# Conditioned mixture-of-experts block with shared expert, adapters and gated FFN

A Trainium2 kernel in raw Bass, and a series of changes to it. Each change is traced through the code, then its result is given.

The kernel takes 4096 tokens in 8 groups of 512 and runs one hand-written instruction stream per engine, with SP and Pool issuing most of the DMAs. A shared expert passes over the groups in three chunks each: PE multiplies split high and low operands into PSUM, ACT applies Silu and makes the high halves, and DVE forms products and low halves and adds the result into `xres`. Pool scatters token rows and zero pads into 72 slot tiles in DRAM, which SP loads back in 36 pairs for the routed experts; their outputs are stored, gathered and combined, and then pass through adapters and a gated FP8 FFN. Order between engines, and reuse of a PSUM bank or SBUF buffer across them, rests on semaphore counts, most of them computed from the group, chunk or pair index. `add_shared` reads banks 6 and 7, `routed_T` writes banks 2 and 3, and `routed_down` writes banks 5 and 6.

## The inputs

The reference program's inputs, by name, type and shape:

~~~text
x: float32 [128, 32, 256]
itok_B_0_7: int32 [128]
fside_8xS_0: float32 [8, 32]
itok_B_0_6: int32 [128]
L0_cond_weights: float32 [8, 32, 32]
L0_ffn_gate_w: float32 [8, 256]
L0_ffn_w1: float32 [8, 176, 256]
L0_ffn_w2: float32 [8, 256, 176]
L0_ffn_w3: float32 [8, 176, 256]
L0_ffn_sw1: float32 [352, 256]
L0_ffn_sw2: float32 [256, 352]
L0_ffn_sw3: float32 [352, 256]
L1_cond_W: float32 [256, 256]
L1_cond_A: float32 [8, 16, 256]
L1_cond_Bm: float32 [8, 256, 16]
L1_cond_scalings: float32 [8]
L1_ffn_w_gating: float32 [2, 256, 1024]
L1_ffn_w_linear: float32 [1024, 256]
~~~

## The kernel

This version passes the check below. Parts that the changes do not touch are left out, as marked.

~~~python
from contextlib import ExitStack
import numpy as np
import concourse.bass as bass
from concourse import mybir
F32 = mybir.dt.float32
F32R = mybir.dt.float32r
BF16 = mybir.dt.bfloat16
F8 = mybir.dt.float8e4
I32 = mybir.dt.int32
ALU = mybir.AluOpType
ACT = mybir.ActivationFunctionType
AX = mybir.AxisListType
P = 128
BATCH, CH, D = 128, 32, 256
TOK = BATCH * CH
TILES = TOK // P
GT = 4
GTOK = GT * P
GROUPS = TILES // GT
BPT = P // CH
E, INNER = 8, 176
SHARED = 2 * INNER
HALF = INNER // 2
SC = 118
SCH = [(0, SC), (SC, SC), (2 * SC, SHARED - 2 * SC)]
KC = D // P
HID = 1024
HC = HID // P
SLOT_TILES = 2 * TILES + E
PAIRS = SLOT_TILES // 2
WORDS = SLOT_TILES // 8
SHIFT = 15
W_STEPS = PAIRS // 2 - 2
TAIL = 2 * TILES
TROW = 34
C_ID, C_LOW, C_BLK, C_CH, C_N16, C_PART, C_DESC, C_EXCL, C_J = 0, 128, 256, 260, 261, 262, 264, 272, 336
C_PACK = C_J + SLOT_TILES
C_DUMP = C_PACK + SLOT_TILES
C_COLS = C_DUMP + E
FP8_MAX = 240.0
COND = ((0, 1), (2, 3))
def adaln_ffn(nc, subjects, adapters, consts, table, x, gate, sw13, sw2, rw13, rw2, l1w, scal, wgate, wlin, out, slots_in, slots_out):
# ... lines 43 to 48 left out
    with ctx:
        base = [(nc.sbuf_base + 63) // 64 * 64]
        def at(name, shape, dt, place=None):
            place = base if place is None else place
            size = int(np.prod(shape[1:])) * mybir.dt.size(dt)
            t = nc.alloc_sbuf_tensor_at(name, shape, dt, offset=place[0])
            place[0] += (size + 63) // 64 * 64
            return t
        def sem(name):
            return ctx.enter_context(nc.semaphore(name))
        def psum(name, shape, dt=F32):
            return ctx.enter_context(nc.psum_tensor(name, shape, dt))
# ... lines 61 to 124 left out
        def hidden(name, place):
            return (at("sil" + name, [SC, 2, GTOK], F32, place), at("hsf" + name, [SC, 2, GTOK], F32, place),
                    at("hsh" + name, [SC, 3, GTOK], F32R, place), at("hsl" + name, [SC, 3, GTOK], F32R, place))
# ... lines 128 to 183 left out
        act8 = at("act8", [P, HC, GTOK], F8, q)
        ob = at("ob", [P, GT, D], BF16, q)
        fin = at("fin", [P, 2, GT, D], F32, q)
        assert q[0] <= after_routed
        bank = [psum(f"bank{i}", [P, 512]) for i in range(8)]
        S = {}
        def s(name):
            if name not in S:
                S[name] = sem(name)
            return S[name]
        for name in ("ids_in subj_in const_in gate_in sw_in rows_ready zeroed c_link c_prep rowi_ready bd_ready "
                     "cond_done xt_ready T_done xtT_ready logit_psum logit_kept "
                     "padded m_sub m_exp r_ob r_rank r_link r_slots r_pads r_expert sw_hi sw_split scattered "
                     "xs_in xs_T xs_hi xs_split g_done u_done sil_ready h_ready hh_ready hs_split z_done z_added "
                     "rw_in rw_hi rw_split "
                     "xr_T xr_hi xr_split up_done silr_ready hr_ready hr_T hr_hi hr_split y_done y_kept "
                     "l1_in l1_hi l1_ready y_stored "
                     "comb_a comb_done xm_T xm_hi xm_split xa_done xa_m xa_hi xa_split H_done h8_ready "
                     "gate_done up2_done gel_ready ff1_ready act_ready act8_ready down_done ob_ready fin_ready last0 last1").split():
            s(name)
        x_in = [sem(f"x_in{g}") for g in range(GROUPS)]
        w_in = [sem(f"w_in{g}") for g in range(GROUPS)]
        xt_kept = [sem(f"xt_kept{k}") for k in range(2)]
        xg_in = [sem(f"xg_in{k}") for k in range(2)]
        y_out = [sem(f"y_out{k}") for k in range(2)]
# ... lines 209 to 214 left out
        def _(sp):
# ... lines 216 to 225 left out
            def keep_xt(i, k):
                sp.wait_ge(s("xt_ready"), i * GT + GT)
                sp.dma_start(xt[:, bass.ds(i * GT, GT), :], xtr[:, k]).then_inc(xt_kept[k], 16)
            with sp.Fori(0, GROUPS // 2 - 1) as half:
                for k in range(2):
                    keep_xt(half * 2 + k, k)
            sp.wait_ge(xt_kept[0], 16 * (GROUPS // 2 - 1))
            sp.dma_start(xs[:, :, :], xt[:, 0:GT, :]).then_inc(s("xs_in"), 16)
            for k in range(2):
                keep_xt(GROUPS - 2 + k, k)
            for k in range(2):
                sp.wait_ge(xt_kept[k], 16 * GROUPS // 2)
            sp.dma_start(w13raw[:, :, :].rearrange("p a f -> p (a f)"), rw13.rearrange("p a f -> p (a f)")).then_inc(s("rw_in"), 16)
            sp.dma_start(w2raw[:, :, :].rearrange("p a f -> p (a f)"), rw2.rearrange("p a f -> p (a f)")).then_inc(s("rw_in"), 16)
            with sp.Fori(1, GROUPS) as i:
                sp.wait_ge(s("xs_T"), i)
                sp.dma_start(xs[:, :, :], xt[:, bass.ds(i * GT, GT), :]).then_inc(s("xs_in"), 16)
            sp.wait_ge(s("scattered"), 16 * (2 * TILES + E - 2))
            sp.wait_ge(s("xs_in"), 16 * GROUPS)
            sp.dma_start(xg[:, 0], sin_t[0]).then_inc(xg_in[0], 16)
            sp.dma_start(xg[:, 1], sin_t[1]).then_inc(xg_in[1], 16)
            sp.dma_start(l1st[:, :, :], l1w).then_inc(s("l1_in"), 16)
            sp.wait_ge(s("padded"), 16 * 2)
            for k in range(2):
                sp.wait_ge(s("xr_T"), k + 1)
                sp.dma_start(xg[:, k], sin_t[k + 2]).then_inc(xg_in[k], 16)
            with sp.Fori(1, PAIRS // 2 - 1) as half:
                i = half * 2
                for k in range(2):
                    sp.wait_ge(s("xr_T"), i + k + 1)
                    sp.dma_start(xg[:, k], sin_t[bass.ds(i + k + 2, 1)].rearrange("a p j f -> p (a j) f")).then_inc(xg_in[k], 16)
                    sp.wait_ge(s("y_kept"), i + k - 1)
                    sp.dma_start(sout_t[bass.ds(i + k - 2, 1)].rearrange("a p j f -> p (a j) f"), yr[:, k].rearrange("p (j f) -> p j f", j=2)).then_inc(y_out[k], 16)
                for st, src, cols in ((wgst, wgate, KC * 2 * HID // W_STEPS), (wlst, wlin, HC * D // W_STEPS)):
                    sp.dma_start(st[:, bass.ds(half * cols - cols, cols)], src[:, bass.ds(half * cols - cols, cols)]
# ... lines 261 to 266 left out
            sp.sem_inc(s("y_stored"), 1)
            with sp.Fori(0, GROUPS // 2 - 1) as half:
                i = half * 2
                for k in range(2):
# ... lines 271 to 280 left out
        def _(pool):
            pool.memset(onesc[:, :], 1.0).then_inc(s("c_prep"), 1)
            pool.memset(onesb[:, :], 1.0).then_inc(s("c_prep"), 1)
            pool.memset(zero[:, :], 0.0).then_inc(s("c_prep"), 1)
            pool.wait_ge(s("rowi_ready"), 1)
            for g in range(GROUPS):
                for t in range(g * GT, (g + 1) * GT):
                    pool.indirect_dma_start(out=wrow[:, t, :], out_offset=None, in_=table,
                                            in_offset=bass.IndirectOffsetOnAxis(rowi[:, t:t + 1], 0)).then_inc(w_in[g], 16)
                if g >= 1:
                    pool.wait_ge(w_in[g - 1], 16 * GT)
# ... lines 292 to 296 left out
            pool.wait_ge(s("c_prep"), 3)
            pool.dma_start(tail, zero[:, :].unsqueeze(1).broadcast_to([P, SLOT_TILES - TAIL, D])).then_inc(s("zeroed"), 16)
            pool.wait_ge(s("r_slots"), 1)
            pool.wait_ge(s("zeroed"), 16)
            for k in range(2):
                pool.wait_ge(xt_kept[k], 16 * GROUPS // 2)
            for t in range(TILES):
                for k in range(2):
                    pool.indirect_dma_start(out=slots_in, out_offset=bass.IndirectOffsetOnAxis(slot[:, k, t:t + 1], 0),
                                            in_=xt[:, t, :], in_offset=None).then_inc(s("scattered"), 16)
            pool.wait_ge(s("r_pads"), 1)
            for e in range(E):
                pool.indirect_dma_start(out=slots_in, out_offset=bass.IndirectOffsetOnAxis(padi[:, e:e + 1], 0),
                                        in_=zero[:, :], in_offset=None).then_inc(s("scattered" if e < E - 2 else "padded"), 16)
            pool.wait_ge(s("y_stored"), 1)
            def gather(g):
                if g >= 2:
                    pool.wait_ge(s("comb_done"), (g - 1) * GT)
                for j in range(GT):
                    for k, buf in enumerate((ga, gb)):
                        pool.indirect_dma_start(out=buf[:, g % 2, j, :], out_offset=None, in_=slots_out,
                                                in_offset=bass.IndirectOffsetOnAxis(slot[:, k, g * GT + j:g * GT + j + 1], 0)
                                                ).then_inc(yg_in[g % 2] if g else first_in[j], 16)
            def final(g):
                for h in range(2):
                    pool.wait_ge(s("ob_ready"), g * 2 + h + 1)
                    if h == 0 and g >= 2:
                        pool.wait_ge(o_out[g % 2], 16 * (g // 2))
                    pool.tensor_tensor(fin[:, g % 2, 2 * h:2 * h + 2, :].rearrange("p a b -> p (a b)"),
# ... lines 326 to 336 left out
        def _(act):
# ... lines 338 to 352 left out
            act.activation(sw13h[:, :, :].rearrange("p a b -> p (a b)"), swst[:, :], ACT.Copy)
            act.activation(sw2h[:, :, :].rearrange("p a b -> p (a b)"), sw2st[:, :], ACT.Copy).then_inc(s("sw_hi"), 1)
            with act.Fori(1, GROUPS // 2) as half:
                for k in range(2):
                    conditioned(half * 2 + k, k)
            def shared_x_hi(i, first=False):
                act.wait_ge(s("xs_T"), i + 1)
                if not first:
                    act.wait_ge(s("u_done"), i * 3)
                for c in range(KC):
                    act.activation(xsh[:, c, :], bank[4 + c][:, :], ACT.Copy).then_inc(s("xs_hi"), 1)
            def shared_act(i, buffers=hidden_s, first=False):
                sil, hsf, hsh, _ = buffers
                for c, (_, rows) in enumerate(SCH):
                    b = c % 2
                    act.wait_ge(s("g_done"), i * 3 + c + 1)
                    if c >= 2:
                        act.wait_ge(s("h_ready"), i * 3 + c - 1)
                    act.activation(sil[0:rows, b, :], bank[b][0:rows, :], ACT.Silu).then_inc(s("sil_ready"), 1)
                    act.wait_ge(s("h_ready"), i * 3 + c + 1)
                    if c == 0 and not first:
                        act.wait_ge(s("z_done"), i * 2)
                    act.activation(hsh[0:rows, c, :], hsf[0:rows, b, :], ACT.Copy).then_inc(s("hh_ready"), 1)
            def routed_weight_hi(i):
                act.wait_ge(s("rw_in"), 32)
                act.activation(w13h[:, bass.ds(i, 1), :].rearrange("p a f -> p (a f)"),
                               w13raw[:, bass.ds(i, 1), :].rearrange("p a f -> p (a f)"), ACT.Copy)
                act.activation(w2h[:, bass.ds(i, 1), :].rearrange("p a f -> p (a f)"),
                               w2raw[:, bass.ds(i, 1), :].rearrange("p a f -> p (a f)"), ACT.Copy
                               ).then_inc(s("rw_hi"), 1)
            shared_x_hi(0, True)
            act.wait_ge(s("m_sub"), 1)
            act.activation(r2[:, :, :], r1[:, :, :], ACT.Exp).then_inc(s("m_exp"), 1)
            for k in range(2):
                act.wait_ge(xt_kept[k], 16 * GROUPS // 2)
            shared_act(0, first=True)
            shared_x_hi(1)
            routed_weight_hi(0)
            with act.Fori(1, GROUPS - 1) as i:
                shared_act(i)
                shared_x_hi(i + 1)
                routed_weight_hi(i)
            routed_weight_hi(GROUPS - 1)
            def routed_x_hi(i, k):
                act.wait_ge(s("xr_T"), i + 1)
                act.activation(xgh[:, k, :], bank[2 + k][:, :], ACT.Copy).then_inc(s("xr_hi"), 1)
            def routed_silu(i):
                for j in range(2):
                    act.wait_ge(s("up_done"), 2 * i + j + 1)
                    act.activation(silr[:, j, :], bank[j][:, 0:INNER], ACT.Silu).then_inc(s("silr_ready"), 1)
            def routed_h_hi(i):
                act.wait_ge(s("hr_T"), i + 1)
                act.activation(hrh[:, :], bank[4][0:HALF, :], ACT.Copy).then_inc(s("hr_hi"), 1)
            def routed_y(i, k, first=False):
                act.wait_ge(s("y_done"), i + 1)
                if not first:
                    act.wait_ge(y_out[k], i * 8 - 8 * k)
                act.activation(yr[:, k, :], bank[5 + k][:, :], ACT.Copy).then_inc(s("y_kept"), 1)
            act.wait_ge(s("scattered"), 16 * (2 * TILES + E - 2))
            routed_x_hi(0, 0)
            routed_x_hi(1, 1)
            routed_silu(0)
            def routed(i, k, first=False):
                routed_h_hi(i - 1)
                routed_x_hi(i + 1, k)
                routed_silu(i)
                routed_y(i - 1, k, first)
            routed(1, 0, True)
            routed(2, 1, True)
            with act.Fori(1, PAIRS // 2 - 1) as half:
                for k in range(2):
                    routed(half * 2 + 1 + k, k)
# ... lines 425 to 434 left out
            def x_hi(g, first=False):
                act.wait_ge(s("xm_T"), g + 1)
                if not first:
                    act.wait_ge(s("H_done"), g * 2)
                for c in range(KC):
                    act.activation(xmh[:, c, :], bank[4 + c][:, :], ACT.Copy).then_inc(s("xm_hi"), 1)
            def xa_hi(g):
                act.wait_ge(s("xa_m"), g + 1)
                act.activation(xah[:, :], xaf[:, :], ACT.Copy).then_inc(s("xa_hi"), 1)
# ... lines 444 to 451 left out
            def down_out(g, h, first=False):
                act.wait_ge(s("down_done"), g * 2 + h + 1)
                if not first:
                    act.wait_ge(s("fin_ready"), g * 2 - 1 + h)
                act.activation(ob[:, 2 * h:2 * h + 2, :].rearrange("p a b -> p (a b)"), bank[6 + h][:, :],
                               ACT.Copy).then_inc(s("ob_ready"), 1)
            def ffn(g, first=False, last=False):
                for c in range(HC):
                    gelu(g, c, first)
                    if c == 5 and not last:
                        x_hi(g + 1)
                if not last:
# ... lines 464 to 468 left out
            ffn(0, first=True)
            with act.Fori(1, GROUPS - 1) as g:
                ffn(g)
            ffn(GROUPS - 1, last=True)
        @block.vector
        def _(dve):
            def stand(g, col):
                if not isinstance(g, int):
                    dve.tensor_copy(spare[:, col:col + 1], cst[:, 0:1])
            links = [0]
            def link(ins):
                links[0] += 1
                ins.then_inc(s("c_link"), 1)
                dve.wait_ge(s("c_link"), links[0])
# ... lines 483 to 506 left out
            def keep_logits(i, bk=5):
                dve.wait_ge(s("logit_psum"), i + 1)
                dve.tensor_copy(logit[:, bass.ds(i * GT, GT), :].rearrange("p a b -> p (a b)"),
                                bank[bk][:, 0:GT * E]).then_inc(s("logit_kept"), 1)
            def keep_xT_logits(i, bk=5):
                keep_xT(i)
                keep_logits(i - 1, bk)
# ... lines 514 to 520 left out
            dve.wait_ge(s("sw_in"), 32)
            dve.wait_ge(s("sw_hi"), 1)
            dve.tensor_tensor(sw13l[:, :, :].rearrange("p a b -> p (a b)"), swst[:, :],
                              sw13h[:, :, :].bitcast(F32).rearrange("p a b -> p (a b)"), ALU.subtract)
            dve.tensor_tensor(sw2l[:, :, :].rearrange("p a b -> p (a b)"), sw2st[:, :],
                              sw2h[:, :, :].bitcast(F32).rearrange("p a b -> p (a b)"), ALU.subtract).then_inc(s("sw_split"), 1)
            with dve.Fori(1, GROUPS - 2) as i:
                block_diagonal(i + 2)
                keep_xT_logits(i)
            for i in range(GROUPS - 2, GROUPS):
                keep_xT_logits(i, 1)
            def shared_x_lo(i):
                for c in range(KC):
                    dve.wait_ge(s("xs_hi"), i * KC + c + 1)
                    dve.tensor_tensor(xsl[:, c, :], bank[4 + c][:, :], xsh[:, c, :].bitcast(F32),
                                      ALU.subtract).then_inc(s("xs_split"), 1)
            def shared_mul(i, chunks=range(3), buffers=hidden_s):
                sil, hsf, hsh, hsl = buffers
                for c in chunks:
                    rows, b = SCH[c][1], c % 2
                    dve.wait_ge(s("sil_ready"), i * 3 + c + 1)
                    dve.wait_ge(s("u_done"), i * 3 + c + 1)
                    dve.tensor_tensor(hsf[0:rows, b, :], sil[0:rows, b, :], bank[2 + b][0:rows, :],
                                      ALU.mult).then_inc(s("h_ready"), 1)
                    dve.wait_ge(s("hh_ready"), i * 3 + c + 1)
                    dve.tensor_tensor(hsl[0:rows, c, :], hsf[0:rows, b, :], hsh[0:rows, c, :].bitcast(F32),
                                      ALU.subtract).then_inc(s("hs_split"), 1)
            def add_shared(i):
                for h in range(2):
                    dve.wait_ge(s("z_done"), i * 2 + h + 1)
                    rows = xres[:, bass.ds(i * GT + 2 * h, 2), :].rearrange("p a b -> p (a b)")
                    dve.tensor_tensor(rows, rows, bank[6 + h][:, :], ALU.add).then_inc(s("z_added"), 1)
            def routed_weight_lo(i):
                dve.wait_ge(s("rw_hi"), i + 1)
                for raw, hi, lo in ((w13raw, w13h, w13l), (w2raw, w2h, w2l)):
                    ins = dve.tensor_tensor(lo[:, bass.ds(i, 1), :].rearrange("p a f -> p (a f)"),
                                            raw[:, bass.ds(i, 1), :].rearrange("p a f -> p (a f)"),
                                            hi[:, bass.ds(i, 1), :].bitcast(F32).rearrange("p a f -> p (a f)"), ALU.subtract)
                ins.then_inc(s("rw_split"), 1)
            def over_e(v):
                return v.unsqueeze(2).broadcast_to([P, TILES, E])
            desc = cst[:, C_DESC:C_DESC + E].unsqueeze(1).broadcast_to([P, TILES, E])
            shared_x_lo(0)
            keep_logits(GROUPS - 1, 1)
            dve.wait_ge(s("logit_kept"), GROUPS)
            link(dve.tensor_reduce(s1[:, :], logit[:, :, :], AX.X, ALU.max))
            dve.tensor_tensor(r1[:, :, :], logit[:, :, :], over_e(s1[:, :]), ALU.subtract).then_inc(s("m_sub"), 1)
            dve.wait_ge(s("m_exp"), 1)
            link(dve.tensor_reduce(s2[:, :], r2[:, :, :], AX.X, ALU.add))
            link(dve.reciprocal(s1[:, :], s2[:, :]))
            link(dve.tensor_tensor(r3[:, :, :], r2[:, :, :], over_e(s1[:, :]), ALU.mult))
            def pick(scores, hot, top, tmp, near):
                link(dve.tensor_reduce(top, scores, AX.X, ALU.max))
                link(dve.tensor_tensor(tmp, scores, over_e(top), ALU.is_equal))
                link(dve.tensor_tensor(tmp, tmp, desc, ALU.mult))
                link(dve.tensor_reduce(near, tmp, AX.X, ALU.max))
                link(dve.tensor_tensor(hot, tmp, over_e(near), ALU.is_equal))
            pick(r3[:, :, :], oh1[:, :, :], prob[:, 0, :], r1[:, :, :], s1[:, :])
            shared_mul(0, [0])
            link(dve.scalar_tensor_tensor(r2[:, :, :], oh1[:, :, :], -2.0, r3[:, :, :], ALU.mult, ALU.add))
            pick(r2[:, :, :], oh2[:, :, :], prob[:, 1, :], r1[:, :, :], s1[:, :])
            shared_mul(0, [1])
            link(dve.tensor_tensor(ohb[:, :, :], oh1[:, :, :], oh2[:, :, :], ALU.add))
            with nc.allow_low_precision("counts up to 32 are exact in bfloat16"):
                dve.tensor_reduce(cntb[:, :], ohb[:, :, :].rearrange("p t e -> p e t"), AX.X, ALU.add).then_inc(s("r_ob"), 1)
            shared_mul(0, [2])
            shared_x_lo(1)
            dve.wait_ge(s("r_rank"), 1)
            link(dve.tensor_scalar(n1[:, :], bank[3][:, TILES * E:TILES * E + E], float(P - 1), None, ALU.add))
            link(dve.tensor_scalar(n2[:, :], n1[:, :], 7, None, ALU.arith_shift_right))
            link(dve.tensor_copy(nt[:, :], n2[:, :]))
            link(dve.tensor_tensor(nn[:, :, :], nt[:, :].unsqueeze(1).broadcast_to([P, E, E]),
# ... lines 593 to 601 left out
            link(dve.tensor_copy(slot[:, :, :], s3[:, :, :]))
            dve.sem_inc(s("r_slots"), 1)
            routed_weight_lo(0)
            add_shared(0)
            dump = cst[:, C_DUMP:C_DUMP + E]
            link(dve.scalar_tensor_tensor(d1[:, :], start[:, :], float(P), n1[:, :], ALU.mult, ALU.add))
# ... lines 608 to 611 left out
            link(dve.tensor_tensor(padi[:, :], d2[:, :], dump, ALU.add))
            dve.sem_inc(s("r_pads"), 1)
            link(dve.tensor_tensor(te1[:, :, :], cst[0:1, C_J:C_J + SLOT_TILES].unsqueeze(2).broadcast_to([1, SLOT_TILES, E]),
                                   end[0:1, :].unsqueeze(1).broadcast_to([1, SLOT_TILES, E]), ALU.is_ge))
            link(dve.tensor_reduce(te2[:, :], te1[:, :, :], AX.X, ALU.add))
            link(dve.tensor_scalar(te3[:, :], te2[:, :], float(E - 1), None, ALU.min))
            link(dve.tensor_tensor(te2[:, :], te3[:, :], cst[0:1, C_PACK:C_PACK + SLOT_TILES], ALU.mult))
            by_word = te2[:, :].rearrange("p (q m) -> p q m", m=8)
            dve.tensor_reduce(low5[:, :], by_word[:, :, 0:5], AX.X, ALU.add)
            dve.tensor_reduce(high3[:, :], by_word[:, :, 5:8], AX.X, ALU.add)
            link(dve.tensor_reduce(next2[:, :], by_word[:, :, 0:2], AX.X, ALU.add))
            dve.tensor_copy(lowi[:, :], low5[:, :])
            dve.tensor_copy(highi[:, WORDS - 1:WORDS], high3[:, WORDS - 1:WORDS])
            link(dve.scalar_tensor_tensor(highi[:, 0:WORDS - 1], next2[:, 1:WORDS], float(E ** 3), high3[:, 0:WORDS - 1],
                                          ALU.mult, ALU.add))
            link(dve.tensor_scalar(highs[:, :], highi[:, :], SHIFT, None, ALU.logical_shift_left))
            link(dve.tensor_tensor(tword[:, :], highs[:, :], lowi[:, :], ALU.bitwise_or))
            dve.sem_inc(s("r_expert"), 1)
            with dve.Fori(1, GROUPS - 1) as i:
                shared_mul(i)
                shared_x_lo(i + 1)
                routed_weight_lo(i)
                add_shared(i)
            routed_weight_lo(GROUPS - 1)
            def routed_x_lo(i, k):
                dve.wait_ge(s("xr_hi"), i + 1)
                dve.tensor_tensor(xgl[:, k, :], bank[2 + k][:, :], xgh[:, k, :].bitcast(F32),
                                  ALU.subtract).then_inc(s("xr_split"), 1)
            def routed_mul(i):
                for j in range(2):
                    dve.wait_ge(s("silr_ready"), 2 * i + j + 1)
                    dve.tensor_tensor(hr[:, j, :], silr[:, j, :], bank[j][:, INNER:2 * INNER],
                                      ALU.mult).then_inc(s("hr_ready"), 1)
            def routed_h_lo(i):
                dve.wait_ge(s("hr_hi"), i + 1)
                dve.tensor_tensor(hrl[:, :], bank[4][0:HALF, :], hrh[:, :].bitcast(F32),
                                  ALU.subtract).then_inc(s("hr_split"), 1)
            routed_x_lo(0, 0)
            routed_x_lo(1, 1)
            routed_mul(0)
            with dve.Fori(0, PAIRS // 2 - 1) as half:
                for k in range(2):
                    i = half * 2 + 1 + k
                    routed_h_lo(i - 1)
                    routed_x_lo(i + 1, k)
                    routed_mul(i)
            routed_h_lo(PAIRS - 2)
            routed_mul(PAIRS - 1)
            routed_h_lo(PAIRS - 1)
            dve.wait_ge(s("l1_in"), 16 + 32 * W_STEPS)
            dve.tensor_scalar(wg8[:, :, :, :].rearrange("p a b c -> p (a b c)"), wgst[:, :], FP8_MAX, -FP8_MAX,
                              ALU.min, ALU.max, saturate=False)
# ... lines 664 to 668 left out
            def combine_a(g, k, j):
                dve.scalar_tensor_tensor(ga[:, k, j, :], ga[:, k, j, :], prob[:, 0, bass.ds(g * GT + j, 1)],
                                         xres[:, bass.ds(g * GT + j, 1), :].rearrange("p a b -> p (a b)"),
                                         ALU.mult, ALU.add).then_inc(s("comb_a"), 1)
            def combine_b(g, k, j):
                dve.wait_ge(s("comb_a"), g * GT + j + 1)
                dve.scalar_tensor_tensor(xm[:, k, j, :], gb[:, k, j, :], prob[:, 1, bass.ds(g * GT + j, 1)],
                                         ga[:, k, j, :], ALU.mult, ALU.add).then_inc(s("comb_done"), 1)
            def gathered(g, k):
                dve.wait_ge(yg_in[k], g * 64 + 64 * k)
            def x_lo(g):
                for c in range(KC):
                    dve.wait_ge(s("xm_hi"), g * KC + c + 1)
                    dve.tensor_tensor(xml[:, c, :], bank[4 + c][:, :], xmh[:, c, :].bitcast(F32),
                                      ALU.subtract).then_inc(s("xm_split"), 1)
            def xa_mask(g):
                nb = GT * BPT
                dve.wait_ge(s("xa_done"), g + 1)
                dve.tensor_tensor(xaf[:, :].rearrange("p (b c) -> p b c", b=nb), bank[4][:, :].rearrange("p (b c) -> p b c", b=nb),
                                  amask[:, bass.ds(g * nb, nb)].unsqueeze(2).broadcast_to([P, nb, CH]),
                                  ALU.mult).then_inc(s("xa_m"), 1)
            def xa_lo(g):
                dve.wait_ge(s("xa_hi"), g + 1)
                dve.tensor_tensor(xal[:, :], xaf[:, :], xah[:, :].bitcast(F32), ALU.subtract).then_inc(s("xa_split"), 1)
            def to_h8(g, k):
                for c in range(KC):
                    dve.wait_ge(s("H_done"), g * KC + c + 1)
                    stand(g, 1 + c)
                    dve.tensor_scalar(h8[:, k, c, :], bank[5 - c][:, :], FP8_MAX, -FP8_MAX, ALU.min, ALU.max,
                                      saturate=False).then_inc(s("h8_ready"), 1)
            def gated(g, c, first):
                b = c % 2
                dve.wait_ge(s("ff1_ready"), g * HC + c + 1)
                if c == 1 and not first:
                    dve.wait_ge(s("down_done"), g * 2)
                if c >= 4 or not first:
# ... lines 705 to 714 left out
            def to_act8(c):
                dve.tensor_scalar(act8[:, c, :], actb[:, c % 4, :], FP8_MAX, -FP8_MAX, ALU.min, ALU.max,
                                  saturate=False).then_inc(s("act8_ready"), 1)
            dve.wait_ge(s("y_stored"), 1)
            shared_mul(GROUPS - 1, buffers=hidden_late)
            for j in range(GT):
                dve.wait_ge(first_in[j], 32)
# ... lines 722 to 725 left out
            x_lo(0)
            add_shared(GROUPS - 1)
            xa_mask(0)
            xa_lo(0)
# ... lines 730 to 764 left out
        def _(pe):
            def stand(g, bk):
                if not isinstance(g, int):
                    pe.matmul(bank[bk][0:32, 0:2], onesc[:, 0:32], onesc[:, 0:2], start=True, stop=True)
            def three(dst, ah, al, bh, bl, first, last):
                pe.matmul(dst, al, bh, start=first, stop=False, skip_group_check=True)
                pe.matmul(dst, ah, bl, start=False, stop=False, skip_group_check=True)
                return pe.matmul(dst, ah, bh, start=False, stop=last, skip_group_check=True)
            def shared_T(i, first=False):
                pe.wait_ge(s("xs_in"), (i + 1) * 16)
                if not first:
                    pe.wait_ge(s("xs_split"), i * KC)
                for c in range(KC):
                    for j in range(GT):
                        ins = pe.transpose(bank[4 + c][:, j * P:(j + 1) * P], xs[:, j, c * P:(c + 1) * P], ident)
                ins.then_inc(s("xs_T"), 1)
# ... lines 781 to 813 left out
            router(0, True)
            with pe.Fori(1, GROUPS // 2 - 1) as half:
                for k in range(2):
                    i = half * 2 + k
# ... lines 818 to 822 left out
            pe.wait_ge(s("logit_kept"), GROUPS - 3)
            shared_T(0, True)
            router(GROUPS - 3, bk=1)
            transpose_xt(GROUPS - 1, 1)
            router(GROUPS - 2, bk=1)
            router(GROUPS - 1, bk=1)
            def ranks():
                pe.wait_ge(s("r_ob"), 1)
                pe.wait_ge(s("h_ready"), 2)
                hot = ohb[:, :, :].rearrange("p t e -> p (t e)")
                pe.matmul(bank[3][:, 0:TILES * E], lowb[:, :], hot, start=True, stop=False, skip_group_check=True)
                pe.wait_ge(s("c_prep"), 3)
                for d in range(1, TILES):
                    pe.matmul(bank[3][:, d * E:TILES * E], onesb[:, :], hot[:, 0:(TILES - d) * E],
                              start=False, stop=(d == TILES - 1), skip_group_check=True)
                pe.matmul(bank[3][:, TILES * E:TILES * E + E], onesb[:, :], cntb[:, :], start=False, stop=True,
                          skip_group_check=True).then_inc(s("r_rank"), 1)
            def shared_up(i, first=False, parts=range(6)):
                if parts[0] == 0:
                    pe.wait_ge(s("xs_split"), (i + 1) * KC)
                for part in parts:
                    c, factor = part // 2, part % 2
                    r0, rows = SCH[c]
                    if part == 2 and first:
                        pe.wait_ge(s("logit_kept"), GROUPS)
                    if c >= 2 or not first:
                        pe.wait_ge(s("h_ready" if factor else "sil_ready"), i * 3 + (c - 1 if c >= 2 else 0))
                    col = factor * SHARED + r0
                    for k in range(KC):
                        ins = three(bank[2 * factor + c % 2][0:rows, :], sw13h[:, k, col:col + rows],
                                    sw13l[:, k, col:col + rows], xsh[:, k, :], xsl[:, k, :], k == 0, k == KC - 1)
                    ins.then_inc(s("u_done" if factor else "g_done"), 1)
            def shared_down(i, buffers=hidden_s, first=False, chunks=range(3)):
                _, _, hsh, hsl = buffers
                if not first and chunks[0] == 0:
                    pe.wait_ge(s("z_added"), i * 2)
                for c in chunks:
                    rows = SCH[c][1]
                    pe.wait_ge(s("hs_split"), i * 3 + c + 1)
                    for j in range(GT):
                        ins = three(bank[6 + j // 2][:, (j % 2) * D:(j % 2 + 1) * D],
                                    hsh[0:rows, c, j * P:(j + 1) * P], hsl[0:rows, c, j * P:(j + 1) * P],
                                    sw2h[0:rows, c, :], sw2l[0:rows, c, :], c == 0 and j % 2 == 0, c == 2)
                        if c == 2 and j % 2 == 1:
                            ins.then_inc(s("z_done"), 1)
            pe.wait_ge(s("sw_split"), 1)
            shared_up(0, True)
            shared_T(1)
            ranks()
            shared_down(0, first=True)
            pe.wait_ge(s("r_slots"), 1)
            with pe.Fori(1, GROUPS - 2) as i:
                shared_up(i)
                shared_T(i + 1)
                shared_down(i)
            shared_up(GROUPS - 2)
            shared_T(GROUPS - 1)
            shared_down(GROUPS - 2, chunks=range(2))
            def routed_T(i, k, first=False):
                pe.wait_ge(xg_in[k], i * 8 + 16 - 8 * k)
                if not first:
                    pe.wait_ge(s("xr_split"), i - 1)
                for j in range(2):
                    for c in range(KC):
                        col = (j * KC + c) * P
                        ins = pe.transpose(bank[2 + k][:, col:col + P], xg[:, k, j, c * P:(c + 1) * P], ident)
                ins.then_inc(s("xr_T"), 1)
            def routed_up(i, k, experts, first=False):
                pe.wait_ge(s("xr_split"), i + 1)
                if not first:
                    pe.wait_ge(s("hr_ready"), 2 * i)
                for j in range(2):
                    for c in range(KC):
                        x_at = slice((j * KC + c) * P, (j * KC + c + 1) * P)
                        wh, wl = (w[:, bass.ds(experts[j], 1), c * SHARED:(c + 1) * SHARED].rearrange("p a f -> p (a f)")
                                  for w in (w13h, w13l))
                        ins = three(bank[j][:, 0:SHARED], xgh[:, k, x_at], xgl[:, k, x_at], wh, wl, c == 0, c == KC - 1)
                    ins.then_inc(s("up_done"), 1)
            def routed_hT(i, first=False):
                pe.wait_ge(s("hr_ready"), 2 * i + 2)
                if not first:
                    pe.wait_ge(s("hr_split"), i)
                for j in range(2):
                    for c in range(2):
                        col = (j * 2 + c) * P
                        ins = pe.transpose(bank[4][0:HALF, col:col + P], hr[:, j, c * HALF:(c + 1) * HALF], ident)
                ins.then_inc(s("hr_T"), 1)
            def routed_down(i, k, experts, first=False):
                pe.wait_ge(s("hr_split"), i + 1)
                if not first:
                    pe.wait_ge(s("y_kept"), i - 1)
                for j in range(2):
                    for c in range(2):
                        h_at = slice((j * 2 + c) * P, (j * 2 + c + 1) * P)
                        wh, wl = (w[:, bass.ds(experts[j], 1), c * D:(c + 1) * D].rearrange("p a f -> p (a f)")
                                  for w in (w2h, w2l))
                        ins = three(bank[5 + k][:, j * D:(j + 1) * D], hrh[:, h_at], hrl[:, h_at], wh, wl,
                                    c == 0 and j == 0, c == 1)
                ins.then_inc(s("y_done"), 1)
            def experts_of(q):
                word = pe.value_load(tword[0:1, bass.ds(q, 1)], min_val=0, max_val=E ** 10 - 1)
                one = [(word // E ** m) % E for m in range(10)]
                return [one[m:m + 2] for m in range(0, 10, 2)]
            def routed(n, k, before, now, first=False):
                routed_hT(n - 1, n == 1 if first else False)
                routed_T(n + 1, k)
                routed_up(n, 1 - k, now)
                routed_down(n - 1, k, before, first)
            pe.wait_ge(s("r_expert"), 1)
            ex = experts_of(0)
            pe.wait_ge(s("h_ready"), (GROUPS - 1) * 3)
            routed_T(0, 0, True)
            routed_T(1, 1, True)
            shared_down(GROUPS - 2, chunks=[2])
            pe.wait_ge(s("rw_split"), GROUPS)
            routed_up(0, 0, ex[0], True)
            for m in range(4):
                routed(1 + m, m % 2, ex[m], ex[m + 1], m < 2)
            with pe.Fori(1, WORDS - 1) as q:
                ex = experts_of(q)
                for m in range(4):
                    routed(q * 4 + 1 + m, m % 2, ex[m], ex[m + 1])
            ex = experts_of(WORDS - 1)
            for m in range(2):
                routed(PAIRS - 3 + m, m % 2, ex[m], ex[m + 1])
            routed_hT(PAIRS - 2)
            routed_up(PAIRS - 1, 1, ex[3])
            routed_down(PAIRS - 2, 0, ex[2])
            routed_hT(PAIRS - 1)
            shared_up(GROUPS - 1, parts=[0])
            routed_down(PAIRS - 1, 1, ex[3])
            def mid_T(g, k, first=False):
# ... lines 955 to 963 left out
            def adapters_down(g):
                pe.wait_ge(s("xm_split"), (g + 1) * KC)
                for c in range(KC):
                    ins = three(bank[4][:, :], l1h[:, 2, c * P:(c + 1) * P], l1l[:, 2, c * P:(c + 1) * P],
                                xmh[:, c, :], xml[:, c, :], c == 0, c == KC - 1)
                ins.then_inc(s("xa_done"), 1)
            def linear(g, o):
                if o == 1:
                    pe.wait_ge(s("xa_m"), g + 1)
                o_at = slice(o * P, (o + 1) * P)
                for c in range(KC):
                    three(bank[5 - o][:, :], l1h[:, c, o_at], l1l[:, c, o_at], xmh[:, c, :], xml[:, c, :], c == 0, False)
            def adapters_up(g):
                pe.wait_ge(s("xa_split"), g + 1)
                for o in range(KC):
                    o_at = slice(o * P, (o + 1) * P)
                    three(bank[5 - o][:, :], l1h[:, 3, o_at], l1l[:, 3, o_at], xah[:, :], xal[:, :], False, True
                          ).then_inc(s("H_done"), 1)
            def ffn_up(g, k, c, first):
# ... lines 983 to 988 left out
                for half, bk, done in ((0, b, "gate_done"), (1, 2 + b, "up2_done")):
# ... lines 990 to 992 left out
                    ins.then_inc(s(done), 1)
            def ffn_down(g, half, first, chunks=range(HC)):
                if chunks[0] == 0:
                    if not first:
                        pe.wait_ge(s("ob_ready"), g * 2)
                    elif half == 0:
                        pe.wait_ge(s("z_added"), 2 * GROUPS)
                last = isinstance(g, int) and g == GROUPS - 1
                if not last:
                    pe.wait_ge(s("act8_ready"), g * HC + (chunks[-1] + 1 if half == 0 else HC))
                    stand(g, 6 if half == 0 and chunks[0] == 0 else 7)
                for c in chunks:
                    if last:
                        pe.wait_ge(s("act8_ready"), g * HC + (c + 1 if half == 0 else HC))
                    for j in range(2 * half, 2 * half + 2):
                        ins = pe.matmul(bank[6 + half][:, (j % 2) * D:(j % 2 + 1) * D], act8[:, c, j * P:(j + 1) * P],
                                        wl8[:, c, :], start=(c == 0 and j % 2 == 0), stop=(c == HC - 1),
                                        skip_group_check=True)
                if chunks[-1] == HC - 1:
                    ins.then_inc(s("down_done"), 1)
            shared_up(GROUPS - 1, parts=range(1, 6))
# ... lines 1014 to 1057 left out
def _by_partition(a, parts=P):
    k = a.shape[-2] // parts
    a = a.reshape(*a.shape[:-2], k, parts, a.shape[-1])
    return np.moveaxis(a, -2, 0)
def kernel(x, itok_B_0_7, fside_8xS_0, itok_B_0_6, L0_cond_weights, L0_ffn_gate_w, L0_ffn_w1, L0_ffn_w2, L0_ffn_w3,
# ... lines 1063 to 1092 left out
    for name, a in ins.items():
        a = np.ascontiguousarray(a)
        arrays[f"in_{name}"] = a
        args.append(nc.dram_tensor(f"in_{name}", a.shape, mybir.dt.from_np(a.dtype), kind="ExternalInput").ap())
    out = nc.dram_tensor("out_x", (TOK, D), F32, kind="ExternalOutput").ap()
    slots_in = nc.dram_tensor("slots_in", ((SLOT_TILES + E) * P, D), F32).ap()
    slots_out = nc.dram_tensor("slots_out", (SLOT_TILES * P, D), F32).ap()
# ... lines 1100 to 1103 left out
~~~

## The check

Each version is built for the chip and then run in the instruction-level simulator with its race detector on. The run must end, and the outputs must be finite and agree with the reference within bounds. A version can fail by a data race (a PSUM bank conflict among them), a semaphore race, a deadlock, NaN or inf, wrong values, a read of memory that it has not written, or a refusal by the build. The simulator fills memory that was never written with NaN and refuses most reads of bytes that still belong to an earlier tile.

## Change 1, to the kernel above

~~~diff
--- before.py
+++ after.py
@@ -193,7 +193,7 @@
             return S[name]
         for name in ("ids_in subj_in const_in gate_in sw_in rows_ready zeroed c_link c_prep rowi_ready bd_ready "
                      "cond_done xt_ready T_done xtT_ready logit_psum logit_kept "
-                     "padded m_sub m_exp r_ob r_rank r_link r_slots r_pads r_expert sw_hi sw_split scattered "
+                     "m_sub m_exp r_ob r_rank r_link r_slots r_pads r_expert sw_hi sw_split scattered "
                      "xs_in xs_T xs_hi xs_split g_done u_done sil_ready h_ready hh_ready hs_split z_done z_added "
                      "rw_in rw_hi rw_split "
                      "xr_T xr_hi xr_split up_done silr_ready hr_ready hr_T hr_hi hr_split y_done y_kept "
@@ -240,12 +240,11 @@
             with sp.Fori(1, GROUPS) as i:
                 sp.wait_ge(s("xs_T"), i)
                 sp.dma_start(xs[:, :, :], xt[:, bass.ds(i * GT, GT), :]).then_inc(s("xs_in"), 16)
-            sp.wait_ge(s("scattered"), 16 * (2 * TILES + E - 2))
+            sp.wait_ge(s("scattered"), 16 * (2 * TILES + E))
             sp.wait_ge(s("xs_in"), 16 * GROUPS)
             sp.dma_start(xg[:, 0], sin_t[0]).then_inc(xg_in[0], 16)
             sp.dma_start(xg[:, 1], sin_t[1]).then_inc(xg_in[1], 16)
             sp.dma_start(l1st[:, :, :], l1w).then_inc(s("l1_in"), 16)
-            sp.wait_ge(s("padded"), 16 * 2)
             for k in range(2):
                 sp.wait_ge(s("xr_T"), k + 1)
                 sp.dma_start(xg[:, k], sin_t[k + 2]).then_inc(xg_in[k], 16)
@@ -307,7 +306,7 @@
             pool.wait_ge(s("r_pads"), 1)
             for e in range(E):
                 pool.indirect_dma_start(out=slots_in, out_offset=bass.IndirectOffsetOnAxis(padi[:, e:e + 1], 0),
-                                        in_=zero[:, :], in_offset=None).then_inc(s("scattered" if e < E - 2 else "padded"), 16)
+                                        in_=zero[:, :], in_offset=None).then_inc(s("scattered"), 16)
             pool.wait_ge(s("y_stored"), 1)
             def gather(g):
                 if g >= 2:
@@ -408,7 +407,7 @@
                 if not first:
                     act.wait_ge(y_out[k], i * 8 - 8 * k)
                 act.activation(yr[:, k, :], bank[5 + k][:, :], ACT.Copy).then_inc(s("y_kept"), 1)
-            act.wait_ge(s("scattered"), 16 * (2 * TILES + E - 2))
+            act.wait_ge(s("scattered"), 16 * (2 * TILES + E))
             routed_x_hi(0, 0)
             routed_x_hi(1, 1)
             routed_silu(0)
@@ -854,7 +853,7 @@
                     ins.then_inc(s("u_done" if factor else "g_done"), 1)
             def shared_down(i, buffers=hidden_s, first=False, chunks=range(3)):
                 _, _, hsh, hsl = buffers
-                if not first and chunks[0] == 0:
+                if not first:
                     pe.wait_ge(s("z_added"), i * 2)
                 for c in chunks:
                     rows = SCH[c][1]
@@ -871,13 +870,10 @@
             ranks()
             shared_down(0, first=True)
             pe.wait_ge(s("r_slots"), 1)
-            with pe.Fori(1, GROUPS - 2) as i:
+            with pe.Fori(1, GROUPS - 1) as i:
                 shared_up(i)
                 shared_T(i + 1)
                 shared_down(i)
-            shared_up(GROUPS - 2)
-            shared_T(GROUPS - 1)
-            shared_down(GROUPS - 2, chunks=range(2))
             def routed_T(i, k, first=False):
                 pe.wait_ge(xg_in[k], i * 8 + 16 - 8 * k)
                 if not first:
@@ -930,10 +926,8 @@
                 routed_down(n - 1, k, before, first)
             pe.wait_ge(s("r_expert"), 1)
             ex = experts_of(0)
-            pe.wait_ge(s("h_ready"), (GROUPS - 1) * 3)
             routed_T(0, 0, True)
             routed_T(1, 1, True)
-            shared_down(GROUPS - 2, chunks=[2])
             pe.wait_ge(s("rw_split"), GROUPS)
             routed_up(0, 0, ex[0], True)
             for m in range(4):
~~~

The change drops `padded` for full `scattered` waits, runs PE group GROUPS - 2 wholly inside the loop, removes the `h_ready` wait before `routed_T`, and makes every non-first `shared_down` wait on `z_added`. Two things are to be checked: whether banks 2 and 3 are fully read by `shared_mul(GROUPS - 2)` before `routed_T` writes them, and whether every `z_added` wait is reachable.

`routed_T(0, 0, True)` writes bank 2 and `routed_T(1, 1, True)` bank 3. `shared_mul(6)` reads `bank[2 + b]`, so banks 2, 3, 2 for its three chunks, raising `h_ready` to 19, 20 and 21. PE's loop now ends with a whole `shared_down(6)`, whose chunk 2 waits for `hs_split` >= 21. The subtract behind that count waited for `hh_ready` >= 21, and the ACT copy behind that one waited for `h_ready` >= 21. All three reads are over when PE leaves the loop.

`shared_down(i)` waits for `z_added` >= 2i, the adds of groups 0 to i - 1. Those adds need `z_done` up to 2i, which earlier PE calls gave. For i = 6 the count is 12, from `add_shared(5)`. A call for group 7 needs 14, from `add_shared(6)` in DVE's loop, and `z_done` 13 and 14 come from the loop's `shared_down(6)`.

`scattered` receives 72 * 16 = 1152. Both SP and ACT wait for exactly that total, so every scatter has landed, pads included.

Verdict: it passes the check.

Result: the version passed the check.

## Change 2, on top of change 1

~~~diff
--- before.py
+++ after.py
@@ -645,8 +645,10 @@
                 dve.wait_ge(s("hr_hi"), i + 1)
                 dve.tensor_tensor(hrl[:, :], bank[4][0:HALF, :], hrh[:, :].bitcast(F32),
                                   ALU.subtract).then_inc(s("hr_split"), 1)
+            dve.wait_ge(s("hs_split"), (GROUPS - 1) * 3)
             routed_x_lo(0, 0)
             routed_x_lo(1, 1)
+            add_shared(GROUPS - 2)
             routed_mul(0)
             with dve.Fori(0, PAIRS // 2 - 1) as half:
                 for k in range(2):
~~~

The change adds on DVE an `hs_split` wait before `routed_x_lo(0, 0)` and an `add_shared(GROUPS - 2)` call before `routed_mul(0)`, with the DVE loop unchanged. Two things are to be checked: whether banks 6 and 7 are added into `xres` exactly once for group GROUPS - 2, and whether `z_added` counts still match what each PE wait on it assumes.

DVE's loop `Fori(1, GROUPS - 1)` still covers i = 6, so its last trip ends in `add_shared(6)`: bank 6 goes into `xres` tiles 24 and 25, bank 7 into tiles 26 and 27. The new call reads and writes the same tiles again. Ahead of it DVE waits for `hs_split` >= 21, raised by `shared_mul(6)` before the loop's add; for `rw_hi` 8, raised by ACT behind its group-6 work; for `xr_hi` 1 and 2, raised by ACT behind `routed_T`; and for `z_done` >= 13, raised by PE before the first add. None of these follows `z_added` 13, so the read of tiles 24 and 25 is unordered behind their write.

The Trainium skill's page "VectorE: DVE Perf Modes" treats a same-engine read after write as needing a semaphore, but reports that one intervening op removes the staleness. Five stand here, so by that report this read alone would not be stale on a chip; the race detector's rule is broken.

`z_added` reaches 16 without `add_shared(GROUPS - 1)`, meeting PE's `2 * GROUPS` early, and group 6 is added twice. Those faults show only later.

Verdict: it fails with a data race.

Result: the version failed with a data race.

~~~text
RaceCondition: Single-core race (core 0)
READ(xres_53) without proper synchronization with prior op WRITE(xres_53) which is DVE instruction #170, but this READ is only synchronized with DVE instructions through #165.
Prior Instruction I-1762 : DVE TensorTensor out=[dt.float32@xres_53_set:R[DVE_tmp_1769][[8192, 128], [1, 512]]] in=[dt.float32@xres_53_set:R[DVE_tmp_1769][[8192, 128], [1, 512]], dt.float32@bank6_set:[[512, 128], [1, 512]]] op=AluOpType.add  update:S[z_added]++1
Current Instruction I-1794 : DVE TensorTensor wait:S[z_done]>=13 out=[dt.float32@xres_53_set+6144:[[8192, 128], [1, 512]]] in=[dt.float32@xres_53_set+6144:[[8192, 128], [1, 512]], dt.float32@bank6_set:[[512, 128], [1, 512]]] op=AluOpType.add  update:S[z_added]++1
~~~

## Change 3, to the kernel above

This one passes the check and is taken as given; a later change starts from it.

~~~diff
--- before.py
+++ after.py
@@ -627,11 +627,14 @@
             link(dve.tensor_scalar(highs[:, :], highi[:, :], SHIFT, None, ALU.logical_shift_left))
             link(dve.tensor_tensor(tword[:, :], highs[:, :], lowi[:, :], ALU.bitwise_or))
             dve.sem_inc(s("r_expert"), 1)
-            with dve.Fori(1, GROUPS - 1) as i:
+            with dve.Fori(1, GROUPS - 2) as i:
                 shared_mul(i)
                 shared_x_lo(i + 1)
                 routed_weight_lo(i)
                 add_shared(i)
+            shared_mul(GROUPS - 2)
+            shared_x_lo(GROUPS - 1)
+            routed_weight_lo(GROUPS - 2)
             routed_weight_lo(GROUPS - 1)
             def routed_x_lo(i, k):
                 dve.wait_ge(s("xr_hi"), i + 1)
@@ -646,8 +649,10 @@
                 dve.wait_ge(s("hr_hi"), i + 1)
                 dve.tensor_tensor(hrl[:, :], bank[4][0:HALF, :], hrh[:, :].bitcast(F32),
                                   ALU.subtract).then_inc(s("hr_split"), 1)
+            dve.wait_ge(s("hs_split"), (GROUPS - 1) * 3)
             routed_x_lo(0, 0)
             routed_x_lo(1, 1)
+            add_shared(GROUPS - 2)
             routed_mul(0)
             with dve.Fori(0, PAIRS // 2 - 1) as half:
                 for k in range(2):
~~~

## Change 4, on top of change 3

~~~diff
--- before.py
+++ after.py
@@ -193,7 +193,7 @@
             return S[name]
         for name in ("ids_in subj_in const_in gate_in sw_in rows_ready zeroed c_link c_prep rowi_ready bd_ready "
                      "cond_done xt_ready T_done xtT_ready logit_psum logit_kept "
-                     "padded m_sub m_exp r_ob r_rank r_link r_slots r_pads r_expert sw_hi sw_split scattered "
+                     "m_sub m_exp r_ob r_rank r_link r_slots r_pads r_expert sw_hi sw_split scattered "
                      "xs_in xs_T xs_hi xs_split g_done u_done sil_ready h_ready hh_ready hs_split z_done z_added "
                      "rw_in rw_hi rw_split "
                      "xr_T xr_hi xr_split up_done silr_ready hr_ready hr_T hr_hi hr_split y_done y_kept "
@@ -916,6 +916,8 @@
                 pe.wait_ge(s("hr_split"), i + 1)
                 if not first:
                     pe.wait_ge(s("y_kept"), i - 1)
+                elif i == 1:
+                    pe.wait_ge(s("z_added"), 2 * GROUPS - 2)
                 for j in range(2):
                     for c in range(2):
                         h_at = slice((j * 2 + c) * P, (j * 2 + c + 1) * P)
~~~

The change removes `padded` from the up-front semaphore list and makes the first-time `routed_down` with `i == 1` wait for `z_added` at `2 * GROUPS - 2`. Two things are to be checked: whether `padded`, still used by SP and Pool, is validly created by `s()` at first use, and whether `z_added` reaches that count without DVE waiting on PE work behind this wait.

`s(name)` tests `if name not in S`, makes the semaphore through `sem(name)` and `ctx.enter_context`, and returns `S[name]` on every later call. With `padded` off the list, the first use makes it, inside `with ctx:`, and the other engine's call returns the same object. Pool raises it on e = 6 and e = 7, 2 * 16 = 32, which is SP's wait of `16 * 2`.

The new branch is taken only by `routed_down(1, 1, ...)`, reached from `routed(2, 1, ...)`. It writes `bank[5 + k]`, bank 6. On DVE `add_shared(0)` gives `z_added` 2, the loop over i = 1 to 5 brings 12, and `add_shared(6)` brings 14, which equals `2 * GROUPS - 2`.

That add needs `z_done` 13 and 14 from `shared_down(GROUPS - 2, chunks=[2])`, which PE issues before `routed_up(0, ...)`. The `xr_hi` counts DVE waits for ahead of it are raised by ACT behind `routed_T(0, 0, True)` and `routed_T(1, 1, True)`, also earlier on PE. No circle forms, and count 13 already proves that bank 6 has been read.

Verdict: it passes the check.

Result: the version passed the check.

## Change 5, on top of change 4

~~~diff
--- before.py
+++ after.py
@@ -193,7 +193,7 @@
             return S[name]
         for name in ("ids_in subj_in const_in gate_in sw_in rows_ready zeroed c_link c_prep rowi_ready bd_ready "
                      "cond_done xt_ready T_done xtT_ready logit_psum logit_kept "
-                     "m_sub m_exp r_ob r_rank r_link r_slots r_pads r_expert sw_hi sw_split scattered "
+                     "padded m_sub m_exp r_ob r_rank r_link r_slots r_pads r_expert sw_hi sw_split scattered "
                      "xs_in xs_T xs_hi xs_split g_done u_done sil_ready h_ready hh_ready hs_split z_done z_added "
                      "rw_in rw_hi rw_split "
                      "xr_T xr_hi xr_split up_done silr_ready hr_ready hr_T hr_hi hr_split y_done y_kept "
@@ -627,7 +627,7 @@
             link(dve.tensor_scalar(highs[:, :], highi[:, :], SHIFT, None, ALU.logical_shift_left))
             link(dve.tensor_tensor(tword[:, :], highs[:, :], lowi[:, :], ALU.bitwise_or))
             dve.sem_inc(s("r_expert"), 1)
-            with dve.Fori(1, GROUPS - 2) as i:
+            with dve.Fori(1, GROUPS - 1) as i:
                 shared_mul(i)
                 shared_x_lo(i + 1)
                 routed_weight_lo(i)
~~~

The change puts `padded` back in the semaphore list and extends the DVE shared loop to `Fori(1, GROUPS - 1)`, keeping the separate calls for group GROUPS - 2 after it. Two things are to be checked: whether `add_shared(GROUPS - 2)` adds into `xres` exactly once, and whether `h_ready`, `hs_split`, `xs_split`, `rw_split` and `z_added` rise once per piece of work their waiters expect.

DVE's loop now takes i = 6 as its last trip, while the separate calls for group 6 remain. `add_shared(6)` runs twice, so `xres` gets group 6 twice and `z_added` reaches 16 where 14 is meant. The repeated add stands behind the repeated `shared_mul(6)`, which is met first.

That call waits for `sil_ready` >= 19 and `u_done` >= 19, both long met, and multiplies `sil[0:rows, b, :]` by bank 2. The loop's `add_shared(6)` has waited for `z_done` 14, which PE raises after `routed_T(0, 0, True)` refilled bank 2. `xr_T` 1 has released ACT's `routed_x_hi(0, 0)`, which reads bank 2 into `xgh`. DVE's newest ACT count is `rw_hi` 7, raised before that copy, so the multiply and the copy are unordered. `hidden` lays its buffers out at a given `place`, and `shared_mul(GROUPS - 1, buffers=hidden_late)` takes other buffers once the routed work has run, so the `sil` of `hidden_s` can share bytes with the routed `xgh`; the layout lines are left out. Where it does, the multiply's read of `sil` races the copy's write of `xgh`. Both instructions also read bank 2, and the Trainium skill's page "PSUM — Partial Sum Buffer" counts two reads of one bank and quadrant by different engines at once as a collision.

The other counts are off too: the second `routed_weight_lo(6)` makes `rw_split` 8 before expert 7's low halves exist.

Verdict: it fails with a data race.

Result: the version failed with a data race.

~~~text
RaceCondition: Single-core race (core 0)
READ(sil_98) without proper synchronization with prior op WRITE(xgh_73) which is Activation instruction #112, but this READ is only synchronized with Activation instructions through #109.
Prior Instruction I-1181 : ACT Activation wait:S[xr_T]>=1 out=[dt.float32r@xgh_73_set:[[1024, 128], [1, 512]]] in=[dt.float32@bank2_set:[[512, 128], [1, 512]], 0, 1, 0] func=ActivationFunctionType.Copy  update:S[xr_hi]++1
Current Instruction I-1788 : DVE TensorTensor wait:S[u_done]>=19 out=[dt.float32@hsf_99_set:[[1024, 118], [1, 512]]] in=[dt.float32@sil_98_set:[[1024, 118], [1, 512]], dt.float32@bank2_set:[[512, 118], [1, 512]]] op=AluOpType.mult  update:S[h_ready]++1
~~~
